# A change to a kernel

A Trainium2 kernel in raw Bass. Each change is traced through the code before it is run; then its result is given, and at the end why.

## The inputs

The reference program's inputs, by name, type and shape:

~~~text
L0_attn_x: float32 [8, 512, 128]
L0_attn_Wq: float32 [128, 128]
L0_attn_bq: float32 [128]
L0_attn_Wdown: float32 [128, 32]
L0_attn_bdown: float32 [32]
L0_attn_Wup: float32 [32, 256]
L0_attn_bup: float32 [256]
L0_attn_Wout: float32 [128, 128]
L0_attn_bout: float32 [128]
L0_ffn_ln1_weight: float32 [128]
L0_ffn_ln1_bias: float32 [128]
L0_ffn_ln2_weight: float32 [128]
L0_ffn_ln2_bias: float32 [128]
L0_ffn_qkv_weight: float32 [192, 128]
L0_ffn_proj_weight: float32 [128, 128]
L0_ffn_router_weight: float32 [128, 8]
L0_ffn_moe_w1: float32 [8, 128, 256]
L0_ffn_moe_w2: float32 [8, 256, 128]
~~~

## The kernel

This version passes the check below. Parts that the changes do not touch are left out, as marked.

~~~python
from contextlib import ExitStack
import numpy as np
import concourse.bass as bass
from concourse import mybir
F32 = mybir.dt.float32
BF16 = mybir.dt.bfloat16
U32 = mybir.dt.uint32
ALU = mybir.AluOpType
ACT = mybir.ActivationFunctionType
AX_X = mybir.AxisListType.X
P = 128
S, T, D = 8, 512, 128
TT = T // P
NT = S * TT
H, HD = 16, 8
LAT = 32
G, QH = 4, 4
GW = (QH + 2) * HD
QKV = G * GW
E, FF, TOPK = 8, 256, 2
FH = FF // P
CAP = int(np.ceil(S * T * TOPK / E * 1.25))
CT = CAP // P
SLOTS = E * CAP
HALVES = NT * E // P
# ... lines 26 to 46 stand in the diff
    expert_d = nc.dram_tensor("expert_rows", (SLOTS + TOPK * CAP, D), F32, kind="Internal").ap()
    with ExitStack() as ctx:
        def sb(name, shape, dt=F32):
            return ctx.enter_context(nc.sbuf_tensor(name, shape, dt))
# ... lines 51 to 54 left out
        def room(of, at, *shape):
            n = int(np.prod(shape))
            names = [f"a{k}" for k in range(len(shape))]
            return of[:, at:at + n].rearrange(f"p ({' '.join(names)}) -> p {' '.join(names)}", **dict(zip(names, shape)))
        first = dict(identf=identf, ln1w=ln1w, wqkv=wqkv, ln1b=ln1b, wrouter=wrouter, ln2w=ln2w)
# ... lines 60 to 65 left out
        C = {n: sb("c_" + n, sizes[n], BF16 if n in ("tri", "allones", "earlier") else F32) for n in [*first, *later]}
# ... lines 67 to 76 left out
        xr = room(rows_all, 0, S, TT, D)
        qkv_h = sb("qkv_h", [P, 3, S, TT * D])
        q_all, k_all, v_all = (qkv_h[:, i] for i in range(3))
        prod = sb("prod", [P, 6 * H * H * HD])
        prodA, prodB, prodC = (room(prod, i * 2 * H * H * HD, 2, H * H * HD) for i in range(3))
        zeros = room(prodC[:, 1, :], 0, 1, ROW)
        score = sb("score", [P, 2, TT * H * H])
        hmax = sb("hmax", [P, 2, TT * H])
        hsum = sb("hsum", [P, 2, TT * H])
        stat = sb("stat", [P, NT, 6])
        rows_of = "mean spread dev dev_z inv inv_z off off_z dif sq ratio mean2 dev2 inv2 off2".split()
# ... lines 88 to 94 stand in the diff
        block_out = room(flat, 5120, 2, S, D)
        less0, only0 = room(flat, 7168, P), room(flat, 7296, P)
        wqkv_s, router_s = room(flat, 7424, QKV), room(flat, 7616, E)
        spread2, spread2b, wprojT = room(flat, 7680, P), room(flat, 7808, P), room(flat, 7936, P)
        rlog = room(flat, 8064, NT, E)
        rtmp = room(flat, 8320, NT, E)
# ... lines 101 to 108 left out
        prodB_C = room(prod, 2 * H * H * HD, 4, H * H * HD)
        value_buf = [prodB_C[:, a, :] for a in range(TT)]
        UNIT = S * (S + 1) // 2 * QH * HD
        def from_key(kind, par, t):
            at = (t * S - t * (t - 1) // 2) * QH * HD
# ... lines 114 to 134 left out
        banks = ps("banks", [P, 8 * T])
        bank = [banks[:, i * T:(i + 1) * T] for i in range(8)]
        smax = bank[VALUE_BANK][:, S * G * HD:S * G * HD + 2 * S * QH].rearrange("p (l m) -> p l m", l=2)
        names = """first_in consts_in filled folds_made scaled_made wz_ready wz_kept lat_ready lat_kept wx_ready wx_kept
            router_made turned_w_kept router_ready router_kept wpx_kept
            moments spread_done dev_done off_done zb_done zb_part xn_done turned turn_kept piece_ready piece_kept ratio_done
# ... lines 141 to 149 stand in the diff
        moe_in = [sem(f"moe_in{i}") for i in range(S)]
        xe_in = [sem(f"xe_in{i}") for i in range(2 * 3)]
        block = ctx.enter_context(nc.Block())
        def wait_past(eng, name, count):
            if count > 0:
                eng.wait_ge(W[name] if isinstance(name, str) else name, count)
# ... lines 156 to 158 left out
        PARTS = 3 + 3 * FH + 3
# ... lines 160 to 167 left out
        def piece_bank(k):
            if k < S:
                return (PIECE_BANK, SUM_BANK)[k % 2]
            return PIECE_BANK + (k % 2 if k >= PIECES.index(("px", 2, 0)) else 0)
        def bank_free(k):
            return max([i + 1 for i in range(k) if piece_bank(i) == piece_bank(k)], default=0)
        def block_key(h, par, t):
# ... lines 175 to 193 stand in the diff
        def pv_product(eng, s, a):
            p = score[:, s % 2, a * H * H:(a + 1) * H * H].rearrange("p (h g) -> p h g", g=H)
            v = v_all[:, s, a * D:(a + 1) * D]
            if head_outside(s):
                return eng.tensor_tensor(value_buf[a].rearrange("p (h g d) -> p h g d", g=H, h=H),
# ... lines 199 to 204 left out
        def _(sp):
            def load_x(h):
                sp.dma_start(xn_all[:, h], x.rearrange("s (a p) d -> p a s d", p=P)[:, h]).then_inc(x_in[h], 16)
            load_x(0)
            for n, src in first.items():
                sp.dma_start(C[n][:], src).then_inc(W["first_in"], 16)
            for h in range(1, TT):
                load_x(h)
            for n, src in later.items():
                sp.dma_start(C[n][:], src).then_inc(W["consts_in"], 16)
            sp.wait_ge(W["zero_done"], 1)
            for k in range(CT):
                sp.dma_start(slots_d[k * E * P:(k + 1) * E * P, :].rearrange("(p a) d -> p a d", p=P),
                             zeros.broadcast_to([P, E, ROW])).then_inc(W["zero_out"], 16)
            for s in range(S):
                sp.dma_start(expert_d[1 + s * E * P:1 + (s + 1) * E * P, :].rearrange("(p a) d -> p a d", p=P),
                             zeros[:, :, 0:D].broadcast_to([P, E, D])).then_inc(W["zero_rows"], 16)
            def load_weights(e):
                sp.dma_start(w1_sb[:, e % 2], w1[e]).then_inc(w_in[e % 2], 16)
                sp.dma_start(w2_sb[:, e % 2], w2[e].rearrange("(f p) d -> p f d", p=P)).then_inc(w_in[e % 2], 16)
# ... lines 225 to 230 left out
            sp.wait_ge(W["index_done"], 1)
            sp.wait_ge(W["scattered"], 16 * NT * TOPK)
            sp.wait_ge(W["piece_ready"], len(PIECES))
            load_rows(0)
            load_rows(1)
            sp.dma_start(xr, x.rearrange("s (a p) d -> p (s a) d", p=P).rearrange("p (s a) d -> p s a d", a=TT)).then_inc(W["tail_in"], 16)
            for e in range(E - 2):
                sp.wait_ge(W["part_kept"], PARTS * e + 3)
                sp.wait_ge(W["told"], e + 1)
                load_rows(e + 2)
                sp.wait_ge(W["part_ready"], PARTS * (e + 1))
                load_weights(e + 2)
            for par in range(2):
                sp.wait_ge(ye_out[par], 16 * CT * (E // 2))
            for s in range(S):
# ... lines 246 to 252 stand in the diff
        @block.vector
        def _(dve):
            V = nc.vector
# ... lines 256 to 274 left out
            def spreads(h, end, mean, dev, done):
# ... lines 276 to 283 left out
                V.scalar_tensor_tensor(dev, dif, float(D // 4), sq, ALU.mult, ALU.add).then_inc(W[done], 1)
            def scales(h, end, nth):
                dve.wait_ge(W["dev_done"], nth)
                at = rows_of.index("inv")
# ... lines 288 to 292 left out
            def twice_normed(h):
                for s in range(S // 2, S):
                    i = V.tensor_scalar(zb[:, h % 2, s, 1:], xn_all[:, h, s, 1:], mrow("mean", h)[:, s:s + 1], mrow("inv_z", h)[:, s:s + 1],
                                        ALU.subtract, ALU.mult)
                i.then_inc(W["zb_done"], 1)
            def normed(h):
                dve.wait_ge(W["zb_part"], h + 1)
                dve.wait_ge(W["zb_done"], h + 1)
                for s in range(S):
                    i = V.tensor_scalar(xn_all[:, h, s, :], xn_all[:, h, s, :], mrow("mean", h)[:, s:s + 1], mrow("inv", h)[:, s:s + 1],
                                        ALU.subtract, ALU.mult)
                i.then_inc(W["xn_done"], 1)
            def fold():
                dve.wait_ge(W["first_in"], n_first)
                V.tensor_scalar(keep[:], C["identf"][:, 0:1], -1.0, 1.0, ALU.mult, ALU.add)
                V.tensor_copy(only0[:, 0:1], C["ln1b"][:])
                V.tensor_scalar(less0, C["identf"][:], C["identf"][:, 0:1], None, ALU.subtract).then_inc(W["folds_made"], 1)
# ... lines 310 to 351 left out
            def keep_unit(u):
# ... lines 353 to 357 left out
                for l in range(2):
                    at = (2 * par + l) * QH * HD
# ... lines 360 to 391 left out
            def choices(h, end, nth):
# ... lines 393 to 400 left out
                for k in range(TOPK):
                    hot = by_token(onehot[:, k], h, end)
                    top = mrow("dif" if k == 0 else "sq", h, end)
# ... lines 404 to 437 left out
            V.tensor_tensor(tmp1[:], mrow("sq", 0, TT), mrow("dif", 0, TT), ALU.subtract).then_inc(W["diff_done"], 1)
# ... lines 439 to 443 left out
            gates = gate[:].rearrange("p k (a s) -> p k a s", s=S)
# ... lines 445 to 456 left out
            step(V.scalar_tensor_tensor(placed[:, 0, 0:TOPK * NT // E].rearrange("p n e -> p (n e)").rearrange("p (k n) -> p k n", k=TOPK), dump, 1.0, other[:], ALU.add, ALU.mult))
            behind = placed[:, 0, 0:TOPK * NT // E].rearrange("p n e -> p (n e)").rearrange("p (k n) -> p k n", k=TOPK)
            V.scalar_tensor_tensor(scatter_at[:], slot[:], -1.0, behind, ALU.add, ALU.add).then_inc(W["index_done"], 1)
            def own(ins):
# ... lines 461 to 504 stand in the diff
                V.tensor_tensor(k_all[:, s].rearrange("p (m d) -> p m d", d=HD), src.rearrange("p (m d) -> p m d", d=HD),
                                hsum[:, s % 2].unsqueeze(2).broadcast_to([P, TT * H, HD]), ALU.mult).then_inc(W["ao_done"], 1)
            def gated(s):
# ... lines 508 to 514 stand in the diff
            dve.wait_ge(W["zero_rows"], 16 * S)
            pairs(0, 0)
            pairs(0, 1)
            for s in range(S):
# ... lines 519 to 538 stand in the diff
            def turn(kind, h, g, src):
                k, dst = turn_of(kind, h, g)
                wait_past(pe, "turn_kept", k - 2)
# ... lines 542 to 545 left out
            pe.wait_ge(W["filled"], 2)
            pe.wait_ge(W["folds_made"], 1)
            pe.wait_ge(W["scaled_made"], 1)
# ... lines 549 to 568 stand in the diff
            M.matmul(bank[6][:, 0:D], less0, C["wq"][:], start=True, stop=False)
            M.matmul(bank[6][:, 0:D], C["identf"][0:1, :], C["bq"][:], start=False, stop=True)
            pe.wait_ge(W["lat_kept"], 1)
            M.matmul(bank[6][:, D:2 * D], m33[:], C["wupk"][:], start=True, stop=True)
            M.matmul(bank[6][:, 2 * D:3 * D], m33[:], C["wupv"][:], start=True, stop=True).then_inc(W["wx_ready"], 1)
# ... lines 574 to 577 left out
            M.matmul(bank[7][:, 2 * E:3 * E], wprojT, router_s, start=True, stop=True).then_inc(W["router_ready"], 1)
            def turn_normed(h):
                pe.wait_ge(W["xn_done"], h + 1)
                for g in range(2):
                    turn("x", h, g, xn_all[:, h])
            def value_sums(u):
                par = u % 2
                pe.wait_ge(W["piece_kept"], S)
                pe.wait_ge(W["pv_prod"], u + 1)
                wait_past(pe, "unit_kept", u)
                total = bank[SUM_BANK].rearrange("p (l m d) -> p l m d", l=2, d=HD)
                for t in range(S):
                    i = M.matmul(total[:, :, t * QH:, :], C["identf"][:], from_key(1, par, t).rearrange("p l (m d) -> p l m d", d=HD),
                                 start=(t == 0), stop=(t == S - 1))
                i.then_inc(W["pv_ready"], 1)
            def turn_block(h):
                pe.wait_ge(W["unit_kept"], 2 * h + 2)
                for g in range(2):
                    turn("b", h, g, block_out[:, h % 2])
            def project_block(h):
                if h == 0:
                    pe.wait_ge(W["wpx_kept"], 1)
                    pe.wait_ge(W["wx_kept"], 1)
                wait_past(pe, "proj_read", h)
                wait_past(pe, "h1_done", h)
                for b, lo, hi in PROJ_GROUPS:
                    pe.wait_ge(W["turn_kept"], turn_of("b", h, 0 if hi <= TT else 1)[0])
                    for s in range(lo, hi):
                        i = M.matmul(bank[b][:, (s - lo) * PQ:(s - lo + 1) * PQ], bT[:, s * P:(s + 1) * P], wpx, start=True, stop=True)
                    i.then_inc(W["proj_ready"], 1)
            def project_heads(s):
                pe.wait_ge(W["wx_kept"], 1)
                pe.wait_ge(W["turn_kept"], turn_of("x", TT - 1, s // TT)[0])
# ... lines 611 to 631 stand in the diff
            for h in range(HALVES):
                i = M.matmul(bank[1][:, h * P:(h + 1) * P], mask[:, h * P:(h + 1) * P], C["allones"][:], start=True, stop=True)
            i.then_inc(W["tot_ready"], 1)
            M.matmul(bank[0][:, 0:NT * E], C["tri"][:], mask, start=True, stop=False)
# ... lines 636 to 640 left out
            def expert(e):
                par = e % 2
                def free(k):
                    if PARTS * e + k >= BANKS:
                        pe.wait_ge(W["part_kept"], PARTS * e + k - BANKS + 1)
                    return bank[k % BANKS]
                for q in range(3):
                    dst = free(q)
# ... lines 649 to 653 left out
                for f in range(FH):
                    for m, (at, n) in enumerate(chunks):
                        dst = free(3 + 3 * f + m)
                        pe.wait_ge(W["part_kept"], PARTS * e + m + 1)
                        M.matmul(dst[:, 0:n], w1_sb[:, par, f * P:(f + 1) * P], xeT[:, at:at + n],
                                 start=True, stop=True).then_inc(W["part_ready"], 1)
                for q in range(3):
                    dst = free(3 + 3 * FH + q)
                    pe.wait_ge(W["part_kept"], PARTS * e + 3 + 3 * (FH - 1) + q + 1)
                    for a in range(4 * q, min(4 * q + 4, CT)):
                        for f in range(FH):
# ... lines 665 to 685 stand in the diff
                wait_past(pe, "attn_done", s)
                for a in range(TT):
                    i = M.transpose(bank[OUT_BANK][:, a * P:(a + 1) * P], k_all[:, s, a * D:(a + 1) * D], C["identf"][:])
                i.then_inc(W["ao_ready"], 1)
                pe.wait_ge(W["aoT_done"], s + 1)
                M.matmul(bank[OUT_BANK].rearrange("p (a d) -> p a d", a=TT), C["ones1"][:], C["bout"][:].unsqueeze(1).broadcast_to([1, TT, D]), start=True, stop=False)
                for a in range(TT):
                    i = M.matmul(bank[OUT_BANK][:, a * D:(a + 1) * D], aoT[:, a * P:(a + 1) * P], C["wout"][:], start=False, stop=(a == TT - 1))
                i.then_inc(W["attn_ready"], 1)
            def tail_sum(s):
                wait_past(pe, "silu_done", s - BANKS + 1)
                dst = bank[s % BANKS].rearrange("p (a d) -> p a d", a=TT)
                M.matmul(dst, C["identf"][:], xn_all[:, :, s, :], start=True, stop=False)
                pe.wait_ge(moe_in[s], 16)
                for k in range(TOPK):
                    i = M.matmul(dst, C["identf"][:], yg[:, s, :, k, :], start=False, stop=(k == TOPK - 1))
                i.then_inc(W["tail_sum"], 1)
# ... lines 703 to 741 stand in the diff
            A = nc.scalar
            def twice_normed(h):
                act.wait_ge(W["off_done"], min(h, 1) + 1)
                if h >= 2:
                    act.wait_ge(W["turned"], turn_of("z", h - 2, 1)[0])
                for s in range(S // 2 if h < 2 else S):
                    i = A.activation(zb[:, h % 2, s, 1:], xn_all[:, h, s, 1:], ACT.Identity, bias=mrow("off_z", h)[:, s:s + 1], scale=mrow("inv_z", h)[:, s:s + 1])
                i.then_inc(W["zb_part"], 1)
            def normed(h):
                act.wait_ge(W["zb_part"], h + 1)
                wait_past(act, "zb_done", min(h + 1, 2))
                for s in range(S):
                    i = A.activation(xn_all[:, h, s, :], xn_all[:, h, s, :], ACT.Identity, bias=mrow("off", h)[:, s:s + 1], scale=mrow("inv", h)[:, s:s + 1])
                i.then_inc(W["xn_done"], 1)
            def keep_turned(kind, h, g, dst):
                k, src = turn_of(kind, h, g)
                act.wait_ge(W["turned"], k)
                A.copy(dst[:, g * T:(g + 1) * T], src[:]).then_inc(W["turn_kept"], 1)
            def keep_z(h):
                if h >= 2:
                    act.wait_ge(W["piece_ready"], piece_of("qkv", h - 2, 0)[0])
                for g in range(2):
                    keep_turned("z", h, g, zT[:, h % 2])
            def keep_qkv(h, pieces):
                for j in pieces:
                    k, src = piece_of("qkv", h, j)
                    act.wait_ge(W["piece_ready"], k)
                    two = src[:, 0:2 * ZQ].rearrange("p (a c) -> p a c", a=2)
                    A.copy(block_q[:, h, :, 2 * j:2 * j + 2, :].rearrange("p g a c -> p a g c"), two[:, :, 0:D].rearrange("p a (g c) -> p a g c", g=G))
                    A.copy(block_kv[:, h, 2 * j:2 * j + 2, :], two[:, :, D:]).then_inc(W["piece_kept"], 1)
            def keep_normed(h):
                for g in range(2):
                    k, src = turn_of("x", h, g)
                    act.wait_ge(W["turned"], k)
                    A.activation(v_all[:, g * TT:(g + 1) * TT, h * D:(h + 1) * D], src[:].rearrange("p (s d) -> p s d", s=TT), ACT.Identity,
                                 bias=C["identf"][:, 0:1], scale=keep[:]).then_inc(W["turn_kept"], 1)
            def keep_block(h):
                wait_past(act, "proj_ready", 3 * h)
                for g in range(2):
                    keep_turned("b", h, g, bT)
            def keep_heads(s):
                for a in range(TT):
                    k, src = piece_of("px", s, a)
# ... lines 785 to 791 stand in the diff
                        i = A.copy(qkv_h[:, :, s, at], three)
                    i.then_inc(W["piece_kept"], 1)
            def place_values(h):
                act.wait_ge(W["piece_kept"], piece_of("qkv", h, 0)[0])
                wait_past(act, "pv_prod", 2 * h)
                A.copy(bank[VALUE_BANK][:, 0:S * G * HD].rearrange("p (s g d) -> p s g d", s=S, g=G),
                       block_kv[:, h, :, 0:QKV - D].rearrange("p s (g w) -> p s g w", g=G)[:, :, :, HD:]).then_inc(W["v_placed"], 1)
            def exponentials_of_unit(u):
                act.wait_ge(W["s_diff"], u + 1)
                A.activation(sc2[u % 2], sc2[u % 2], ACT.Exp, scale=SCALE).then_inc(W["s_exp"], 1)
# ... lines 802 to 804 left out
            def rows_of_slots(h):
                act.wait_ge(W["off2_done"], 1 if h < TT - 1 else 2)
                act.wait_ge(W["qk_prod"], 2 * TT * S)
                for s in range(S):
                    i = A.activation(z2x[:, h, s, 2:2 + D], xn_all[:, h, s, :], ACT.Identity, bias=mrow("off2", h)[:, s:s + 1], scale=mrow("inv2", h)[:, s:s + 1])
                i.then_inc(W["z2_done"], 1)
# ... lines 811 to 818 left out
            A.activation(router_s, C["wrouter"][:], ACT.Copy, scale=C["ln2w"][:]).then_inc(W["scaled_made"], 1)
# ... lines 820 to 823 left out
            A.copy(wz[:, QKV:], bank[5][:, QKV:ZQ]).then_inc(W["wz_kept"], 1)
            keep_z(0)
            keep_qkv(0, (3, 2))
            first_roots(1, TT, 2)
            keep_qkv(0, (1, 0))
# ... lines 829 to 844 stand in the diff
            A.copy(m33[0:LAT, 0:1], C["bdown"][:]).then_inc(W["lat_kept"], 1)
            A.activation(spread2, C["identf"][:], ACT.Identity, bias=C["ln2w"][:], scale=0.0)
            A.activation(spread2b, C["identf"][:], ACT.Identity, bias=C["ln2b"][:], scale=0.0).then_inc(W["router_made"], 1)
            A.copy(wprojT, bank[5][:, D:2 * D]).then_inc(W["turned_w_kept"], 1)
# ... lines 849 to 875 stand in the diff
            rows_of_slots(1)
            second_roots(TT - 1, TT, 2)
            act.wait_ge(W["tot_ready"], 1)
            A.copy(tot16[:], bank[1][:, 0:NT * E]).then_inc(W["tot_kept"], 1)
            act.wait_ge(W["diff_done"], 1)
            A.activation(gate[:, 1, :], tmp1[:], ACT.Exp).then_inc(W["route_exp"], 1)
            rows_of_slots(2)
            rows_of_slots(3)
            def exponentials(s):
                act.wait_ge(W["row_diff"], s + 1)
                A.activation(score[:, s % 2, :], score[:, s % 2, :], ACT.Exp, scale=SCALE).then_inc(W["row_exp"], 1)
            def expert(e):
                par = e % 2
                wait_past(act, "part_ready", PARTS * e)
                for m, (at, n) in enumerate(chunks):
                    act.wait_ge(W["part_ready"], PARTS * e + m + 1)
                    A.activation(xeT[:, at:at + n], bank[m % BANKS][:, 0:n], ACT.Identity, bias=C["ln2b"][:], scale=C["ln2w"][:]).then_inc(W["part_kept"], 1)
                for f in range(FH):
                    for m, (at, n) in enumerate(chunks):
                        k = 3 + 3 * f + m
                        act.wait_ge(W["part_ready"], PARTS * e + k + 1)
                        A.activation(hT[:, f, at:at + n], bank[k % BANKS][:, 0:n], ACT.Gelu_apprx_tanh).then_inc(W["part_kept"], 1)
                act.wait_ge(W["gate_known"], e + 1)
                wait_past(act, ye_out[par], 16 * CT * (e // 2))
                for q in range(3):
                    k = 3 + 3 * FH + q
                    act.wait_ge(W["part_ready"], PARTS * e + k + 1)
                    for a in range(4 * q, min(4 * q + 4, CT)):
                        i = A.activation(ye[:, par, a, :], bank[k % BANKS][:, (a % 4) * D:(a % 4 + 1) * D], ACT.Copy, scale=gate_e[:, par, a:a + 1])
                    i.then_inc(W["part_kept"], 1)
            def keep_attention(s):
                act.wait_ge(W["ao_ready"], s + 1)
                wait_past(act, "attn_ready", s)
                A.copy(aoT[:], bank[OUT_BANK]).then_inc(W["aoT_done"], 1)
                act.wait_ge(W["attn_ready"], s + 1)
                A.copy(q_all[:, s, :], bank[OUT_BANK]).then_inc(W["attn_done"], 1)
            def gates(s):
# ... lines 913 to 944 stand in the diff
            Q = nc.gpsimd
            def key_products(u):
                h, par = u // 2, u % 2
                wait_past(pool, "qk_score", u - 1)
                q = block_q[:, h, 2 * par:2 * par + 2].rearrange("p l s (q d) -> p l (s q) d", d=HD)
                for t in reversed(range(S)):
                    pool.wait_ge(W["piece_kept"], piece_of("qkv", h, t // 2)[0])
                    Q.tensor_tensor(from_key(0, par, t).rearrange("p l (m d) -> p l m d", d=HD), q[:, :, t * QH:],
                                    block_key(h, par, t).unsqueeze(2).broadcast_to([P, 2, (S - t) * QH, HD]), ALU.mult).then_inc(W["qk_prod"], 1)
# ... lines 954 to 964 left out
            def read_slots(e):
# ... lines 966 to 968 left out
                wait_past(pool, "part_kept", PARTS * (e - 1))
                wait_past(pool, ye_out[par], 16 * CT * (e // 2))
                Q.tensor_tensor(gate_e[:, par], xe[:, par, :, 0], xe[:, par, :, ROW - 2], ALU.add).then_inc(W["gate_known"], 1)
                Q.tensor_tensor(to_e[:, par], xe[:, par, :, 1], xe[:, par, :, ROW - 1], ALU.add).then_inc(W["told"], 1)
                pool.wait_ge(W["told"], e + 1)
                Q.tensor_scalar(none_e[:, par], to_e[:, par], 0.0, None, ALU.is_equal).then_inc(W["to_known"], 1)
                pool.wait_ge(W["to_known"], 4 * e + 1)
                Q.tensor_tensor(none_e[:, par], none_e[:, par], C["dump"][:, par * NT:par * NT + CT], ALU.mult).then_inc(W["to_known"], 1)
                pool.wait_ge(W["to_known"], 4 * e + 2)
                Q.tensor_tensor(to_e[:, par], to_e[:, par], none_e[:, par], ALU.add).then_inc(W["to_known"], 1)
                pool.wait_ge(W["to_known"], 4 * e + 3)
                Q.tensor_copy(to_at[:, par], to_e[:, par]).then_inc(W["to_known"], 1)
                pool.wait_ge(W["to_known"], 4 * e + 4)
            pool.wait_ge(W["zero_rows"], 16 * S)
            for e in range(E):
                read_slots(e)
                for a in range(CT):
                    if a % 4 == 0:
# ... lines 987 to 992 stand in the diff
    import concourse.bacc as bacc
    import ml_dtypes
    from concourse.bass_utils import run_bass_kernel_spmd
    wup = np.concatenate([np.asarray(L0_attn_Wup), np.asarray(L0_attn_bup)[None]]).reshape(LAT + 1, H, 2, HD)
    col = lambda v: np.asarray(v).reshape(-1, 1)
    own = np.ascontiguousarray
# ... lines 999 to 1003 left out
    arrays = dict(
# ... lines 1005 to 1011 left out
        identf=np.eye(P, dtype=np.float32), ones1=np.ones((1, P), np.float32),
# ... lines 1013 to 1025 left out
~~~

## The check

Each version is built for the chip and then run in the instruction-level simulator with its race detector on. The run must end, and the outputs must be finite and agree with the reference within bounds. A version can fail by a data race, a semaphore race, a deadlock, NaN or inf, wrong values, a read of memory that it has not written, or a refusal by the build. The simulator fills memory that was never written with NaN and refuses most reads of bytes that still belong to an earlier tile.

## Change 1, to the kernel above

~~~diff
--- before.py
+++ after.py
@@ -26,21 +26,20 @@
 EPS = 1e-5
 SCALE = float(1.0 / np.sqrt(np.float32(HD)))
 NEG = -3.0e38
-TURNS = [("z", h, g) for h in range(TT) for g in range(2)]
-TURNS += [(kind, h, g) for kind, h in (("x", 0), ("x", 1), ("b", 0), ("x", 2), ("x", 3), ("b", 1), ("b", 2), ("b", 3)) for g in range(2)]
+TURNS = [(kind, int(h), g) for kind, h in ("z0", "z1", "z2", "x0", "z3", "b0", "x1", "b1", "x2", "x3", "b2", "b3") for g in range(2)]
 PIECES = [("qkv", h, j) for h in range(TT) for j in reversed(range(S // 2))] + [("px", s, a) for s in range(S) for a in range(TT)]
-PX_AFTER = {3: 0, 5: 1}
 PIECE_BANK, VALUE_BANK, SUM_BANK = 2, 3, 4
 PROJ_GROUPS = [(5, 0, 3), (6, 3, 6), (7, 6, 8)]
 PQ = D + E
 ZQ = QKV + E
-PE_QK = [(0, 0), (1, 0), (2, 0), (6, 0), (6, 1), (7, 0), (7, 1)]
-PE_PV = [0, 1, 2, 5, 6, 7]
+PE_PV = [0, 1, 2, 6]
 BANKS = 4
-SCORE_BANK, HEAD_BANK, OUT_BANK = 4, 6, 7
+HEAD_BANK, OUT_BANK = 6, 7
 ROW = D + 4
 FIRST, SECOND = slice(0, D + 2), slice(2, ROW)
-EXPONENTIAL_AFTER = {1: 4, 4: 5}
+EXPONENTIAL_AFTER = {0: 3, 2: 4, 5: 5}
+OUT_AFTER = {0: 1, 1: 2, 4: 3, 6: 4}
+POOL_GATES = S - 2
 def build(nc, x, wq, bq, wdown, bdown, wupk, wupv, wout, bout, ln1w, ln1b, ln2w, ln2b,
           wqkv, wproj, wrouter, w1, w2, cos, sin, identf, ones1, tri, allones, rev8, ebase, dump, earlier, out):
     slots_d = nc.dram_tensor("slot_rows", (SLOTS + S * T * TOPK, ROW), F32, kind="Internal").ap()
@@ -88,7 +87,7 @@
         mom = sb("mom", [P, len(rows_of), NT])
         flat = sb("flat", [P, 8 * CAP])
         zb = room(flat, 0, 2, S, D)
-        wx = room(flat, 0, 7, D)
+        wx = room(flat, 0, 4, D)
         wpx = room(flat, 896, PQ)
         zT = room(flat, 2048, 2, S * P)
         bT = room(flat, 4096, S * P)
@@ -141,9 +140,9 @@
             qk_prod qk_score s_max s_diff s_exp s_sum s_rsum v_placed pv_prod pv_ready unit_kept
             proj_ready h1_done proj_read spread2_done dev2_done off2_done z2_done row_of_logits
             route diff_done route_exp mask_done tot_ready tot_kept pos_ready index_done zero_done zero_out zero_rows scattered
-            own qk_pair qk_summed row_diff row_exp pv_made pv_summed ao_done ao_ready aoT_done attn_ready attn_done
+            own row_diff row_exp pv_made pv_summed ao_done ao_ready aoT_done attn_ready attn_done
             part_ready part_kept told gate_known to_known
-            tail_in tail_sum silu_done gate_done res_done""".split()
+            tail_in tail_sum silu_done gate_done res_done pool_gate pool_res""".split()
         W = {n: sem(n) for n in names}
         x_in = [sem(f"x_in{i}") for i in range(TT)]
         w_in, ye_out, y_out = ([sem(f"{n}{i}") for i in range(2)] for n in ("w_in", "ye_out", "y_out"))
@@ -175,19 +174,12 @@
             return block_kv[:, h, t, 2 * par * 2 * HD:2 * (par + 1) * 2 * HD].rearrange("p (l w) -> p l w", l=2)[:, :, 0:HD]
         def block_value(h, par, t):
             return block_kv[:, h, t, 2 * par * 2 * HD:2 * (par + 1) * 2 * HD].rearrange("p (l w) -> p l w", l=2)[:, :, HD:]
-        def head_inside(s, a):
-            return (s, a // 2) in PE_QK
         def head_outside(s):
             return s in PE_PV
-        def columns(s, a):
-            return {(True, True): (0, True), (True, False): (1, False),
-                    (False, False): (3, True), (False, True): (4, False)}[head_inside(s, a), head_outside(s)]
+        def columns(s):
+            return (1, False) if head_outside(s) else (0, True)
         def qk_product(eng, dst, s, a):
             at = slice(a * D, (a + 1) * D)
-            if head_inside(s, a):
-                return eng.tensor_tensor(dst.rearrange("p (d h g) -> p d h g", h=H, g=H),
-                                         q_all[:, s, at].rearrange("p (d h) -> p d h", d=HD).unsqueeze(3).broadcast_to([P, HD, H, H]),
-                                         k_all[:, s, at].rearrange("p (d g) -> p d g", d=HD).unsqueeze(2).broadcast_to([P, HD, H, H]), ALU.mult)
             return eng.tensor_tensor(dst.rearrange("p (h g d) -> p h g d", h=H, g=H),
                                      q_all[:, s, at].rearrange("p (h d) -> p h d", d=HD).unsqueeze(2).broadcast_to([P, H, H, HD]),
                                      k_all[:, s, at].rearrange("p (g d) -> p g d", d=HD).unsqueeze(1).broadcast_to([P, H, H, HD]), ALU.mult)
@@ -246,7 +238,10 @@
                 sp.dma_start(yg[:, s].rearrange("p a k d -> p a (k d)"),
                              expert_d[1 + s * T * TOPK:1 + (s + 1) * T * TOPK, :].rearrange("(a p k) d -> p a (k d)", p=P, k=TOPK)).then_inc(moe_in[s], 16)
             for s in range(S):
-                sp.wait_ge(W["res_done"], s + 1)
+                if s < POOL_GATES:
+                    sp.wait_ge(W["pool_res"], s + 1)
+                else:
+                    sp.wait_ge(W["res_done"], s - POOL_GATES + 1)
                 sp.dma_start(out[s].rearrange("(a p) d -> p a d", p=P), xr[:, s]).then_inc(y_out[s % 2], 16)
             for par in range(2):
                 sp.wait_ge(y_out[par], 16 * (S // 2))
@@ -461,44 +456,32 @@
                 link("own", ins)
             def pairs(s, p):
                 dve.wait_ge(W["piece_kept"], piece_of("px", s, 2 * p + 1)[0])
-                wait_past(dve, "qk_summed", len([i for i in PE_QK if i < (s, p)]))
                 wait_past(dve, "own", count["own"])
                 for i in range(2):
                     m = qk_product(V, prodA[:, i, :], s, 2 * p + i)
-                if (s, p) in PE_QK:
-                    m.then_inc(W["qk_pair"], 1)
-                    return
                 own(m)
                 own(V.tensor_reduce(score[:, s % 2, 2 * p * H * H:2 * (p + 1) * H * H], prodA.rearrange("p l (m d) -> p (l m) d", d=HD), AX_X, ALU.add))
             rows = lambda v: v.rearrange("p (m g) -> p m g", g=H)
             def differences(s):
-                kinds = [(s, p) in PE_QK for p in range(2)]
-                for lo, hi in ([(0, 2)] if kinds[0] == kinds[1] else [(0, 1), (1, 2)]):
-                    src, top = score[:, s % 2], hmax[:, s % 2, lo * 2 * H:hi * 2 * H]
-                    if kinds[lo]:
-                        dve.wait_ge(W["qk_summed"], PE_QK.index((s, hi - 1)) + 1)
-                        src = banks[:, SCORE_BANK * T:(SCORE_BANK + 2) * T]
-                    src = rows(src[:, lo * T:hi * T])
-                    own(V.tensor_reduce(top, src, AX_X, ALU.max))
-                    i = V.tensor_tensor(rows(score[:, s % 2, lo * T:hi * T]), src, top.unsqueeze(2).broadcast_to([P, (hi - lo) * 2 * H, H]), ALU.subtract)
-                i.then_inc(W["row_diff"], 1)
+                src = rows(score[:, s % 2])
+                own(V.tensor_reduce(hmax[:, s % 2], src, AX_X, ALU.max))
+                V.tensor_tensor(src, src, hmax[:, s % 2].unsqueeze(2).broadcast_to([P, TT * H, H]), ALU.subtract).then_inc(W["row_diff"], 1)
             def totals(s):
                 dve.wait_ge(W["row_exp"], s + 1)
                 own(V.tensor_reduce(hsum[:, s % 2], rows(score[:, s % 2]), AX_X, ALU.add))
                 own(V.reciprocal(hsum[:, s % 2], hsum[:, s % 2]))
             def values(s, p):
-                wait_past(dve, "pv_summed", len([i for i in PE_PV if i < s]))
+                wait_past(dve, "pv_summed", max([2 * n + p + 1 for n, i in enumerate(PE_PV) if i < s], default=0))
                 for a in (2 * p, 2 * p + 1):
                     m = pv_product(V, s, a)
                 if s in PE_PV:
-                    if p:
-                        m.then_inc(W["pv_made"], 1)
+                    m.then_inc(W["pv_made"], 1)
                     return
                 own(m)
                 own(V.tensor_reduce(k_all[:, s, 2 * p * D:2 * (p + 1) * D], prodB_C[:, 2 * p:2 * p + 2].rearrange("p l (m g) -> p (l m) g", g=H), AX_X, ALU.add))
             def normalize(s):
                 if s in PE_PV:
-                    dve.wait_ge(W["pv_summed"], PE_PV.index(s) + 1)
+                    dve.wait_ge(W["pv_summed"], 2 * PE_PV.index(s) + 2)
                     src = bank[HEAD_BANK]
                 else:
                     src = k_all[:, s]
@@ -508,7 +491,7 @@
                 dve.wait_ge(W["silu_done"], s + 1)
                 dve.wait_ge(W["attn_done"], s + 1)
                 V.tensor_tensor(v_all[:, s, :], v_all[:, s, :], q_all[:, s, :], ALU.mult).then_inc(W["gate_done"], 1)
-                dve.wait_ge(W["gate_done"], s + 1)
+                dve.wait_ge(W["gate_done"], s - POOL_GATES + 1)
                 dve.wait_ge(W["tail_in"], 16)
                 V.tensor_tensor(xr[:, s], xr[:, s], v_all[:, s, :].rearrange("p (a d) -> p a d", a=TT), ALU.add).then_inc(W["res_done"], 1)
             dve.wait_ge(W["zero_out"], 16 * CT)
@@ -519,20 +502,16 @@
                 differences(s)
                 if s + 1 < S:
                     pairs(s + 1, 0)
-                totals(s)
-                values(s, 0)
-                if s + 1 < S:
                     pairs(s + 1, 1)
                 if s - 1 in PE_PV:
                     normalize(s - 1)
+                totals(s)
+                values(s, 0)
                 values(s, 1)
                 if s not in PE_PV:
                     normalize(s)
-            for s in range(S - 2):
+            for s in range(POOL_GATES, S):
                 gated(s)
-            normalize(S - 1)
-            gated(S - 2)
-            gated(S - 1)
         @block.tensor
         def _(pe):
             M = nc.tensor
@@ -549,20 +528,26 @@
             M.matmul(bank[5][:, 0:QKV], less0, wqkv_s, start=True, stop=False)
             M.matmul(bank[5][:, 0:QKV], only0, C["wqkv"][:], start=False, stop=True)
             M.matmul(bank[5][:, QKV:ZQ], less0, router_s, start=True, stop=True).then_inc(W["wz_ready"], 1)
-            for h in range(TT):
+            def turn_twice_normed(h):
                 pe.wait_ge(W["zb_part"], h + 1)
                 pe.wait_ge(W["zb_done"], min(h + 1, 2))
                 for g in range(2):
                     turn("z", h, g, zb[:, h % 2])
-                if h == 0:
-                    pe.wait_ge(W["wz_kept"], 1)
-                for j in reversed(range(S // 2)):
+            def project_rows(h, pieces):
+                for j in pieces:
                     k, dst = piece_of("qkv", h, j)
                     pe.wait_ge(W["turn_kept"], turn_of("z", h, j // 2)[0])
                     wait_past(pe, "piece_kept", bank_free(k - 1))
                     for i in range(2):
                         m = M.matmul(dst[:, i * ZQ:(i + 1) * ZQ], zT[:, h % 2, (2 * j + i) * P:(2 * j + i + 1) * P], wz[:], start=True, stop=True)
                     m.then_inc(W["piece_ready"], 1)
+            turn_twice_normed(0)
+            pe.wait_ge(W["wz_kept"], 1)
+            project_rows(0, (3, 2, 1, 0))
+            turn_twice_normed(1)
+            project_rows(1, (3, 2, 1, 0))
+            turn_twice_normed(2)
+            project_rows(2, (3, 2))
             pe.wait_ge(W["consts_in"], n_consts)
             M.matmul(bank[5][0:LAT, 0:D], C["wdown"][:], less0, start=True, stop=True)
             M.transpose(bank[5][:, D:2 * D], C["wproj"][:], C["identf"][:]).then_inc(W["lat_ready"], 1)
@@ -611,21 +596,35 @@
                 for a in range(TT):
                     k, dst = piece_of("px", s, a)
                     wait_past(pe, "piece_kept", bank_free(k - 1))
-                    first = columns(s, a)[0]
+                    first = columns(s)[0]
                     M.matmul(dst[:, 0:3 * D], v_all[:, s, a * D:(a + 1) * D], wx[:, first:first + 3, :].rearrange("p b d -> p (b d)"),
                              start=True, stop=True).then_inc(W["piece_ready"], 1)
-            for u in range(2 * TT):
-                if u >= 2 and u % 2 == 0:
-                    turn_block(u // 2 - 1)
-                value_sums(u)
-                if u >= 2 and u % 2 == 0:
-                    project_block(u // 2 - 1)
-                if u < TT:
-                    turn_normed(u)
-                if u in PX_AFTER:
-                    project_heads(PX_AFTER[u])
-            turn_block(TT - 1)
-            project_block(TT - 1)
+            value_sums(0)
+            project_rows(2, (1, 0))
+            value_sums(1)
+            turn_normed(0)
+            turn_twice_normed(3)
+            turn_block(0)
+            value_sums(2)
+            project_block(0)
+            project_rows(3, (3, 2))
+            value_sums(3)
+            project_rows(3, (1, 0))
+            turn_normed(1)
+            turn_block(1)
+            value_sums(4)
+            project_block(1)
+            turn_normed(2)
+            value_sums(5)
+            turn_normed(3)
+            turn_block(2)
+            value_sums(6)
+            project_block(2)
+            value_sums(7)
+            turn_block(3)
+            project_block(3)
+            project_heads(0)
+            project_heads(1)
             pe.wait_ge(W["mask_done"], 2)
             pe.wait_ge(W["turn_kept"], len(TURNS))
             mask = mask16[:].rearrange("p n e -> p (n e)")
@@ -665,21 +664,13 @@
                             i = M.matmul(dst[:, (a % 4) * P:(a % 4 + 1) * P], hT[:, f, a * P:(a + 1) * P],
                                          w2_sb[:, par, f, :], start=(f == 0), stop=(f == FH - 1))
                     i.then_inc(W["part_ready"], 1)
-            def sum_scores(s, p):
-                n = PE_QK.index((s, p))
-                wait_past(pe, "row_diff", max([i + 1 for i, q in PE_QK[:n] if q == p], default=0))
-                pe.wait_ge(W["qk_pair"], n + 1)
-                for d in range(HD):
-                    i = M.matmul(bank[SCORE_BANK + p].rearrange("p (a m) -> p a m", a=2), C["identf"][:], prodA[:, :, d * H * H:(d + 1) * H * H],
-                                 start=(d == 0), stop=(d == HD - 1))
-                i.then_inc(W["qk_summed"], 1)
-            def sum_values(s):
+            def sum_values(s, p):
                 n = PE_PV.index(s)
-                pe.wait_ge(W["pv_made"], n + 1)
+                pe.wait_ge(W["pv_made"], 2 * n + p + 1)
                 wait_past(pe, "ao_done", PE_PV[n - 1] + 1 if n else 0)
                 for g in range(H):
-                    i = M.matmul(bank[HEAD_BANK].rearrange("p (a h d) -> p a h d", a=TT, h=H), C["identf"][:],
-                                 prodB_C.rearrange("p a (h g d) -> p g a h d", g=H, h=H)[:, g], start=(g == 0), stop=(g == H - 1))
+                    i = M.matmul(bank[HEAD_BANK][:, 2 * p * D:2 * (p + 1) * D].rearrange("p (a h d) -> p a h d", a=2, h=H), C["identf"][:],
+                                 prodB_C[:, 2 * p:2 * p + 2].rearrange("p a (h g d) -> p g a h d", g=H, h=H)[:, g], start=(g == 0), stop=(g == H - 1))
                 i.then_inc(W["pv_summed"], 1)
             def attention_out(s):
                 pe.wait_ge(W["ao_done"], s + 1)
@@ -703,39 +694,33 @@
             pe.wait_ge(W["h1_done"], TT)
             pe.wait_ge(W["proj_read"], TT)
             pe.wait_ge(W["unit_kept"], 2 * TT)
-            sum_scores(0, 0)
-            project_heads(2)
-            sum_scores(1, 0)
-            for s in range(2):
-                sum_values(s)
-                if s == 0:
-                    sum_scores(2, 0)
-                project_heads(s + 3)
-                attention_out(s)
-            sum_values(2)
-            for s in range(5, S):
+            for s in range(2, S):
                 project_heads(s)
-            attention_out(2)
+            sum_values(0, 0)
+            sum_values(0, 1)
+            attention_out(0)
+            sum_values(1, 0)
+            sum_values(1, 1)
             pe.wait_ge(W["index_done"], 1)
             pe.wait_ge(W["piece_kept"], len(PIECES))
             for e in range(E):
                 expert(e)
-            attention_out(3)
-            sum_scores(6, 0)
-            sum_scores(6, 1)
-            attention_out(4)
-            sum_values(5)
-            sum_scores(7, 0)
-            sum_scores(7, 1)
+                if e in OUT_AFTER:
+                    attention_out(OUT_AFTER[e])
+                if e == 0:
+                    sum_values(2, 0)
+                    sum_values(2, 1)
+            pe.wait_ge(W["part_kept"], PARTS * E)
+            for s in range(4):
+                tail_sum(s)
             attention_out(5)
-            sum_values(6)
-            pe.wait_ge(W["part_kept"], PARTS * E)
-            for s in range(S - 2):
+            sum_values(6, 0)
+            sum_values(6, 1)
+            for s in range(4, POOL_GATES):
                 tail_sum(s)
-            sum_values(7)
             attention_out(6)
             attention_out(7)
-            for s in range(S - 2, S):
+            for s in range(POOL_GATES, S):
                 tail_sum(s)
         @block.scalar
         def _(act):
@@ -785,7 +770,7 @@
                     act.wait_ge(W["piece_ready"], k)
                     at = slice(a * D, (a + 1) * D)
                     three = src[:, 0:3 * D].rearrange("p (b d) -> p b d", d=D)
-                    if columns(s, a)[1]:
+                    if columns(s)[1]:
                         A.copy(qkv_h[:, 0:2, s, at], three[:, 1:3])
                         i = A.copy(qkv_h[:, 2, s, at], three[:, 0])
                     else:
@@ -829,16 +814,13 @@
             place_values(0)
             twice_normed(1)
             keep_z(1)
+            exponentials_of_unit(0)
+            keep_qkv(1, (3, 2))
             twice_normed(2)
-            keep_qkv(1, (3, 2, 1, 0))
-            exponentials_of_unit(0)
-            normed(1)
+            keep_qkv(1, (1, 0))
             keep_z(2)
-            twice_normed(3)
-            keep_qkv(2, (3, 2, 1, 0))
             exponentials_of_unit(1)
-            keep_z(3)
-            keep_qkv(3, (3, 2, 1, 0))
+            keep_qkv(2, (3, 2))
             act.wait_ge(W["consts_in"], n_consts)
             act.wait_ge(W["lat_ready"], 1)
             A.copy(m33[0:LAT, 1:], bank[5][0:LAT, 1:D])
@@ -849,27 +831,36 @@
             A.copy(wpx[:, 0:D], C["wproj"][:])
             act.wait_ge(W["wx_ready"], 1)
             three = bank[6][:, 0:3 * D].rearrange("p (b d) -> p b d", d=D)
-            A.copy(wx[:, 4:6, :], three[:, 0:2])
-            A.copy(wx[:, 1:3, :].rearrange("p b (d h) -> p b d h", d=HD), three[:, 0:2].rearrange("p b (h d) -> p b d h", d=HD))
-            A.copy(wx[:, 3, :], three[:, 2])
-            A.copy(wx[:, 0, :].rearrange("p (g d) -> p g d", d=HD), three[:, 2].rearrange("p (d g) -> p g d", d=HD))
-            A.copy(wx[:, 6, :].rearrange("p (g d) -> p g d", d=HD), three[:, 2].rearrange("p (d g) -> p g d", d=HD)).then_inc(W["wx_kept"], 1)
+            A.copy(wx[:, 1:3, :], three[:, 0:2])
+            A.copy(wx[:, 0, :], three[:, 2])
+            A.copy(wx[:, 3, :].rearrange("p (g d) -> p g d", d=HD), three[:, 2].rearrange("p (d g) -> p g d", d=HD)).then_inc(W["wx_kept"], 1)
             act.wait_ge(W["router_ready"], 1)
             A.copy(router[:], bank[7][:, 0:2 * E]).then_inc(W["router_kept"], 1)
             A.copy(wpx[:, D:], bank[7][:, 2 * E:3 * E]).then_inc(W["wpx_kept"], 1)
-            for u in range(2 * TT):
-                if 2 <= u + 1 < 2 * TT:
-                    exponentials_of_unit(u + 1)
-                if u >= 2 and u % 2 == 0:
-                    keep_block(u // 2 - 1)
-                if u < TT:
-                    keep_normed(u)
-                if u in (0, 1):
-                    normed(u + 2)
-                if u % 2 == 1 and u + 1 < 2 * TT:
-                    place_values((u + 1) // 2)
-                if u in PX_AFTER:
-                    keep_heads(PX_AFTER[u])
+            exponentials_of_unit(2)
+            keep_qkv(2, (1, 0))
+            place_values(1)
+            twice_normed(3)
+            keep_normed(0)
+            exponentials_of_unit(3)
+            keep_z(3)
+            keep_block(0)
+            normed(1)
+            keep_qkv(3, (3, 2))
+            exponentials_of_unit(4)
+            place_values(2)
+            keep_qkv(3, (1, 0))
+            keep_normed(1)
+            normed(2)
+            exponentials_of_unit(5)
+            keep_block(1)
+            keep_normed(2)
+            normed(3)
+            exponentials_of_unit(6)
+            place_values(3)
+            keep_normed(3)
+            exponentials_of_unit(7)
+            keep_block(2)
             second_roots(0, TT - 1, 1)
             keep_block(TT - 1)
             rows_of_slots(0)
@@ -913,32 +904,32 @@
                 act.wait_ge(W["tail_sum"], s + 1)
                 act.wait_ge(W["ao_done"], s + 1)
                 A.activation(v_all[:, s, :], bank[s % BANKS], ACT.Silu).then_inc(W["silu_done"], 1)
+            keep_heads(0)
+            keep_heads(1)
+            keep_heads(2)
+            keep_heads(3)
             exponentials(0)
-            keep_heads(2)
+            for s in range(4, S):
+                keep_heads(s)
             exponentials(1)
-            keep_heads(3)
             keep_attention(0)
             exponentials(2)
-            keep_heads(4)
-            keep_attention(1)
-            exponentials(3)
-            for s in range(5, S):
-                keep_heads(s)
-            keep_attention(2)
             for e in range(E):
                 expert(e)
+                if e in OUT_AFTER:
+                    keep_attention(OUT_AFTER[e])
                 if e in EXPONENTIAL_AFTER:
                     exponentials(EXPONENTIAL_AFTER[e])
-            keep_attention(3)
             exponentials(6)
-            keep_attention(4)
+            for s in range(4):
+                gates(s)
+            keep_attention(5)
             exponentials(7)
-            keep_attention(5)
-            for s in range(S - 2):
+            for s in range(4, POOL_GATES):
                 gates(s)
             keep_attention(6)
             keep_attention(7)
-            for s in range(S - 2, S):
+            for s in range(POOL_GATES, S):
                 gates(s)
         @block.gpsimd
         def _(pool):
@@ -987,6 +978,13 @@
                         pool.wait_ge(W["part_kept"], PARTS * e + 3 + 3 * FH + a // 4 + 1)
                     Q.indirect_dma_start(expert_d, bass.IndirectOffsetOnAxis(ap=to_at[:, e % 2, a:a + 1], axis=0),
                                          ye[:, e % 2, a, :], None).then_inc(ye_out[e % 2], 16)
+            pool.wait_ge(W["tail_in"], 16)
+            for s in range(POOL_GATES):
+                pool.wait_ge(W["silu_done"], s + 1)
+                pool.wait_ge(W["attn_done"], s + 1)
+                Q.tensor_tensor(v_all[:, s, :], v_all[:, s, :], q_all[:, s, :], ALU.mult).then_inc(W["pool_gate"], 1)
+                pool.wait_ge(W["pool_gate"], s + 1)
+                Q.tensor_tensor(xr[:, s], xr[:, s], v_all[:, s, :].rearrange("p (a d) -> p a d", a=TT), ALU.add).then_inc(W["pool_res"], 1)
 def kernel(L0_attn_x, L0_attn_Wq, L0_attn_bq, L0_attn_Wdown, L0_attn_bdown, L0_attn_Wup, L0_attn_bup, L0_attn_Wout,
            L0_attn_bout, L0_ffn_ln1_weight, L0_ffn_ln1_bias, L0_ffn_ln2_weight, L0_ffn_ln2_bias, L0_ffn_qkv_weight,
            L0_ffn_proj_weight, L0_ffn_router_weight, L0_ffn_moe_w1, L0_ffn_moe_w2):
~~~

### Trace

1. The hunks in order.
 - Constants: `TURNS` becomes z0 z1 z2 x0 z3 b0 x1 b1 x2 x3 b2 b3; `PX_AFTER` and `PE_QK` go; `PE_PV = [0, 1, 2, 6]`; `OUT_AFTER` and `POOL_GATES = 6` are new.
 - `wx` shrinks from 7 to 4 blocks at offset 0 of `flat`.
 - Semaphores `qk_pair`, `qk_summed` leave; `pool_gate`, `pool_res` enter.
 - `columns(s)` gives first block 1 or 0; `qk_product` has one layout.
 - SP stores wait on `pool_res` for s < 6, else on `res_done`.
 - DVE: score pairs, `differences`, `values` by half, `gated` for s = 6, 7.
 - PE: z turns, `project_rows`, unit loop unrolled; `project_heads(0)`, `(1)` moved behind `project_block(3)`; `sum_values(s, p)`; tail order.
 - ACT: early order, `wx` copies, unit loop unrolled; `keep_heads(0..7)` late; tail order.
 - Pool: gates for s < 6.

2. Turn order. PE issues z0, z1, z2, then `turn_normed(0)`, `turn_twice_normed(3)`, `turn_block(0)`, x1, b1, x2, x3, b2, b3. ACT keeps z0, z1, z2, x0, z3, b0, x1, b1, x2, x3, b2, b3. Both equal `TURNS`, numbers 1 to 24. Does `wait_past(pe, "turn_kept", k - 2)` stall? For b1 (15, 16) it wants 13 and 14, which are `keep_normed(1)`, ahead of `exponentials_of_unit(5)`. For b2 (21, 22) it wants 19 and 20, `keep_normed(3)`, behind `exponentials_of_unit(6)` and `place_values(3)`. That last needs `pv_prod` 6, and `value_sums(5)` is already issued before `turn_block(2)`. No cycle shows among these printed lines; the DVE unit order is left out.

3. Piece order. `PIECES` has qkv h 0..3 with j 3, 2, 1, 0 (indices 0 to 15), then px (0,0) at 16. PE projects rows 0, 1, then 2 in two halves, 3 in two halves; ACT keeps them in that order. Indices 0 to 7 alternate banks 2 and 4, and `value_sums` waits `piece_kept` 8 before using bank 4. These agree.

4. `wx` reads. `wx[:, first:first + 3]` is blocks 0..2 or 1..3, inside four blocks. With first = 1 the order is q, k, v-transposed; `columns(s)[1]` is False, the plain copy. With first = 0 it is v, q, k, and ACT copies `three[:, 1:3]` to q, k and `three[:, 0]` to v. Consistent.

5. Overlap of weights with `zb`. `zb = room(flat, 0, 2, S, D)` fills 0..2047, so `zb[:, 1]` begins at 1024. `wpx = room(flat, 896, PQ)` with PQ = 136 fills 896..1031. Is `zb[:, 1]` finished when `wpx` is filled? ACT now runs `A.copy(wpx[:, D:], ...)`, writing 1024..1031, and only later `twice_normed(3)`, which writes `zb[:, 1, s, 1:]`; its s = 0 row covers 1025..1151. Formerly `twice_normed(3)` and `keep_z(3)` came before the `wpx` copies. So seven router columns of `wpx` are replaced by normalised rows, and column 0 of that `zb` row holds a weight when z3 is transposed. PE reads the damaged `wpx` in `project_block(0)`. This is a value fault.
 Is it also a race? PE's z3 turn waits `zb_part` 4 before `project_block(0)`, so PE's reads are ordered after the overwrite. Between the two ACT writes, ACT takes `piece_ready` for qkv (2,0). PE issues that piece after waiting for (2,1) to be kept, and that keep is an ACT instruction after the `wpx` copy. ScalarE's queue is strict FIFO, though the Trainium skill does not say outright that its completions are in order. The printed lines point to wrong values rather than an unordered access.

6. Moved `project_heads(0)`. PE now runs, in order:
 `project_block(3)`, `project_heads(0)`, `project_heads(1)`, `pe.wait_ge(W["mask_done"], 2)`, and then the `allones` matmuls ending in `i.then_inc(W["tot_ready"], 1)`.
 Inside `project_heads(0)` each piece runs `wait_past(pe, "piece_kept", bank_free(k - 1))`. For px indices 16..23, `piece_bank` is `PIECE_BANK + 0` = 2, because the alternation begins at `PIECES.index(("px", 2, 0))` = 24. Trip a = 0, index 16: the latest earlier holder of bank 2 is index 15, so the wait is 16, satisfied by the sixteen qkv keeps. Trip a = 1, index 17: the holder is 16, so `bank_free(17)` = 17 and PE waits for `piece_kept` 17.

7. Who gives the seventeenth `piece_kept`? The increments are in `keep_qkv` (four per h, sixteen altogether) and in `keep_heads` (one per a). So it must be `keep_heads(0)`, a = 0. In the old ACT stream that ran within the unit loop at u = 3. Now the unrolled section ends `keep_block(2)`, `second_roots(0, TT - 1, 1)`, `keep_block(TT - 1)`, `rows_of_slots(0)`, with no `keep_heads`. The unchanged lines follow: `rows_of_slots(1)`, `second_roots(TT - 1, TT, 2)`, then `act.wait_ge(W["tot_ready"], 1)`. Only after this, the gate exponential and two further `rows_of_slots` does the stream reach `keep_heads(0)`.

8. Could `tot_ready` come from elsewhere? Its one printed increment is on PE's `allones` matmuls, behind `project_heads(1)`. Could ACT pass otherwise? One engine has one instruction stream; the wait blocks everything after it. PE stands at px (0,1) wanting `piece_kept` 17 from ACT; ACT stands at `tot_ready` wanting PE. Neither needs DVE or Pool timing to arrive there: the cycle is in the program orders.

9. The remaining places. `sum_values(s, p)` counts 2n + p + 1 and `values(s, p)` increments `pv_made` once per half: 1, 2 for s = 0, through 8 for s = 6. `normalize` waits `2n + 2`. At s = 3, `values(3, 0)` waits `pv_summed` max(1, 3, 5) = 5, the sum of (2, 0); PE issues it after `expert(0)`, also out of reach here.
 `gated(6)` waits `gate_done` 1, `gated(7)` 2, and SP waits `res_done` 1 and 2: these match. The new Pool operands `v_all`, `q_all`, `xr` are SBUF, which GpSimd can access, unlike PSUM; `pool_gate` separates the multiply from the add.

10. Weighing. The cycle of steps 6 to 8 is certain on every schedule. The `wpx` overwrite of step 5 is certain too, but finite wrong numbers appear in outputs only if the run ends. With PE and ACT blocked before routing totals, `index_done` cannot follow and the outputs are never stored. The forecast is a deadlock between `piece_kept` 17 and `tot_ready` 1.

Verdict before the run: it deadlocks (chance of passing: 2 in 100).

### Result

The version deadlocked.

~~~text
DeadlockException: Deadlock detected!
simulate(): machine quiescent with 31 timeline(s) still parked — deadlock:
  core 0 I-104: parked on SemWait { wait: SyncWait { sync_type: semaphore, id: 154, ant_name: Some("index_done"), wait_mode: sem_ge_imm, wait_value: Some(1), wait_reg: None }, receive_overhead_ns: 0 }
  core 0 I-1460: parked on SemWait { wait: SyncWait { sync_type: semaphore, id: 126, ant_name: Some("piece_kept"), wait_mode: sem_ge_imm, wait_value: Some(17), wait_reg: None }, receive_overhead_ns: 29 }
  core 0 I-2549: parked on SemWait { wait: SyncWait { sync_type: semaphore, id: 151, ant_name: Some("tot_ready"), wait_mode: sem_ge_imm, wait_value: Some(1), wait_reg: None }, receive_overhead_ns: 8 }
  core 0 I-3138: parked on SemWait { wait: SyncWait { sync_type: semaphore, id: 154, ant_name: Some("index_done"), wait_mode: sem_ge_imm, wait_value: Some(1), wait_reg: None }, receive_overhead_ns: 8 }
  core 0 I-806: parked on SemWait { wait: SyncWait { sync_type: semaphore, id: 149, ant_name: Some("route_exp"), wait_mode: sem_ge_imm, wait_value: Some(1), wait_reg: None }, receive_overhead_ns: 7 }
[cut]
~~~

## Trying a fix

Steps 6 to 8 found it: `I-1460` is PE at `piece_kept` 17, `I-2549` ACT at `tot_ready` 1; the message is cut. Heads 0 and 1 must follow `tot_ready`, matching `keep_heads`. Step 5's overlap also needs mending: `wpx` fits at 512, behind the four-block `wx` and below `zb[:, 1]`.

~~~diff
--- before.py
+++ after.py
@@ -89,5 +89,5 @@
         zb = room(flat, 0, 2, S, D)
         wx = room(flat, 0, 4, D)
-        wpx = room(flat, 896, PQ)
+        wpx = room(flat, 512, PQ)
         zT = room(flat, 2048, 2, S * P)
         bT = room(flat, 4096, S * P)
@@ -624,6 +624,4 @@
             turn_block(3)
             project_block(3)
-            project_heads(0)
-            project_heads(1)
             pe.wait_ge(W["mask_done"], 2)
             pe.wait_ge(W["turn_kept"], len(TURNS))
@@ -695,5 +693,5 @@
             pe.wait_ge(W["proj_read"], TT)
             pe.wait_ge(W["unit_kept"], 2 * TT)
-            for s in range(2, S):
+            for s in range(S):
                 project_heads(s)
             sum_values(0, 0)
~~~

PE now signals `tot_ready` before its first head piece, and all eight head projections meet the eight `keep_heads` calls in order. `wpx` fills 512 to 647, formerly part of `wx`, after z2 has left `zb[:, 0]`; z3 uses only the other half. The late `pv_made` and `pv_summed` counts close on paper. The left-out unit order on DVE, or a race in the unrolled loops that the deadlock hid, remains the main risk. Chance of passing: 77 in 100.

The patched version passed the check.

The run confirms that both edits together end and agree with the reference; neither was run alone, and the patched version was not run on a chip. The patch cures the deadlock and separates the weights. It gives up the early PE place of heads 0 and 1. "Heads 0 and 1 must follow `tot_ready`" is too strong: `keep_heads(0)` and `keep_heads(1)` ahead of ACT's `tot_ready` wait would also break the cycle.

## Why change 1 failed

The rule comes from the code: each engine runs its stream in order, so a wait cannot be met by an instruction that stands behind it, directly or through another engine. The kernel before the change was protected by `PX_AFTER`, which paired `project_heads` with `keep_heads` in both unit loops.

The layout of `flat` gives a second rule: two buffers may share bytes only if, on the shared bytes, every use of the one (a write and the reads of what it wrote) is ordered before the next write of the other, whichever of them comes first. Formerly `twice_normed(3)` and `keep_z(3)` preceded the `wpx` copies, which protected the overlap at 1024 to 1031. The runs do not show this fault by itself.

A chip would hang too (not run): no schedule satisfies these waits, and the Trainium skill's "Debugging Trainium Hangs" lists unsatisfiable semaphore waits as a cause.

The trace in hindsight. The forecast of a deadlock was right. Steps 6 to 8 decided it, and they hold.

The second fault, in step 5, also recounts: `twice_normed(3)` overwrites the seven `wpx` columns at 1025 to 1031. The patched version lacks it: `wpx` moves to 512 to 647, inside `zb[:, 0]`, whose last turn is kept by `keep_z(2)` before the copy. Its effect on outputs was not run.

Step 2 rested partly on the unprinted DVE unit order; PE's arrival in `project_heads(0)` settles that doubt.

To carry over. When a producer call or its consumer moves within an engine's stream, find the wait by which the producer gets its buffer back and the consumer that meets it, and check that no wait ahead of that consumer depends, directly or through another engine, on an instruction behind the producer's wait.
